# A change to a kernel

A Trainium2 kernel in raw Bass. Each change is traced through the code before it is run; then its result is given, and at the end why.

## The inputs

The reference program's inputs, by name, type and shape:

~~~text
x: float32 [4, 256, 256]
fside_BxS2xS2_0: float32 [4, 256, 256]
ctx_1024: float32 [4, 256, 128]
L0_attn_Wq: float32 [256, 256]
L0_attn_Wk: float32 [256, 256]
L0_attn_Wv: float32 [256, 256]
L0_attn_Wo: float32 [256, 256]
L0_ffn_w_gate: float32 [256, 1024]
L0_ffn_w_up: float32 [256, 1024]
L0_ffn_w_down: float32 [1024, 256]
L1_attn_norm_w: float32 [256]
L1_attn_W_skip: float32 [512, 256]
L1_attn_W_in: float32 [512, 256]
L1_attn_conv_w: float32 [512, 1, 4]
L1_attn_conv_b: float32 [512]
L1_attn_W_d1: float32 [128, 512]
L1_attn_W_d2: float32 [512, 128]
L1_attn_b_d2: float32 [512]
L1_attn_W_Bm: float32 [16, 512]
L1_attn_W_Cm: float32 [16, 512]
L1_attn_A_log: float32 [512, 16]
L1_attn_W_D: float32 [512]
L1_attn_W_out: float32 [256, 512]
L1_xattn_Wq: float32 [128, 128]
L1_xattn_bq: float32 [128]
L1_xattn_Wk: float32 [128, 128]
L1_xattn_bk: float32 [128]
L1_ffn_router_weight: float32 [32, 256]
L1_ffn_w_gate: float32 [32, 256, 96]
L1_ffn_w_up: float32 [32, 256, 96]
L1_ffn_w_down: float32 [32, 96, 256]
L1_ffn_sw_gate: float32 [256, 512]
L1_ffn_sw_up: float32 [256, 512]
L1_ffn_sw_down: float32 [512, 256]
L1_ffn_sgate_w: float32 [256, 1]
~~~

## The kernel

This version passes the check below. Parts that the changes do not touch are left out, as marked.

~~~python
from contextlib import ExitStack, contextmanager
import numpy as np
import concourse.bass as bass
from concourse import mybir
F32 = mybir.dt.float32
BF16 = mybir.dt.bfloat16
F32R = mybir.dt.float32r
ALU = mybir.AluOpType
ACT = mybir.ActivationFunctionType
AX = mybir.AxisListType
P = 128
B, S, D = 4, 256, 256
TT = S // P
KD = D // P
T = B * S
# ... lines 16 to 19 left out
EI, NS, R, KC = 512, 16, 128, 4
KE = EI // P
NX, FX, FSH = 32, 96, 512
NCH = (NX * FX + FSH) // P
SCH = FSH // P
HALF = T // 2
EPS_LN = 1e-5
EPS_Q = 1e-6
QMAX = 127.0
MAGIC = 12582912.0
ROUNDS = 6
TB = 64
NBLK = S // TB
NQ = 4
@contextmanager
def fresh_addresses(nc):
    nc.disable_value_cache = True
    yield
    nc.disable_value_cache = False
class Count:
    def __init__(self, sem, per, lanes=1):
        self.sem, self.steps, self.per = sem, per, per * lanes
    def credit(self, eng, passes=1):
        eng.sem_inc(self.sem, passes * self.per)
    def now(self, eng, i, k, lane=0):
        eng.wait_ge(self.sem, (i + 1) * self.per + lane * self.steps + k + 1)
    def before(self, eng, i, k, lane=0):
        eng.wait_ge(self.sem, i * self.per + lane * self.steps + k + 1)
    def of(self, eng, b, k):
        eng.wait_ge(self.sem, b * self.per + k + 1)
def counts(sems, lanes=1, **per):
    return [Count(sems.new(name), n, lanes) for name, n in per.items()]
def buffers(ctx, nc):
    def sb(name, shape, dt=F32):
        return ctx.enter_context(nc.sbuf_tensor(name, shape, dt))
    def ps(name, banks=1):
        return ctx.enter_context(nc.psum_tensor(name, [P, 512 * banks], F32))
    return sb, ps
class Semaphores:
    def __init__(self, nc):
        self.nc, self.used, self.stale, self.cleared = nc, [], [], []
    def new(self, name):
        self.used.append(self.nc.alloc_semaphore(name))
        return self.used[-1]
    def clear_stale(self, eng):
        for sem in self.stale:
            eng.sem_clear(sem)
        self.cleared, self.stale = self.stale, []
    def next_phase(self):
        for sem in self.cleared:
            self.nc.release_semaphore(sem)
        self.cleared, self.stale, self.used = [], self.stale + self.used, []
class Norm:
    def __init__(self, ctx, nc):
        sb, _ = buffers(ctx, nc)
        self.nc, self.sems = nc, Semaphores(nc)
        self.X = sb("X", [P, B, TT, D])
        self.XN = sb("XN", [P, B, TT, D])
        self.xnT = sb("xnT", [P, KD, T])
        self.stats = sb("ln_stats", [P, B * TT, 6])
        self.mv = sb("ln_mean_var", [P, B * TT, 2])
        self.ve = sb("ln_var_eps", [P, B * TT])
        self.rstd = sb("ln_rstd", [P, B * TT])
        self.mhalf = sb("minus_half", [P, B * TT])
# ... lines 84 to 89 stand in the diff
        sem = lambda n: nc.alloc_semaphore(n)
        self.x_loaded = [sem(f"x{b}_loaded") for b in range(B)]
        self.consts = sem("consts")
        self.stats_ready = sem("ln_stats_ready")
        self.mv_ready = sem("ln_mv_ready")
# ... lines 95 to 100 stand in the diff
        with fresh_addresses(self.nc):
            for h in range(TT):
                eng.bn_stats(self.stats[:, b * TT + h, :], self.X[:, b, h, :]).then_inc(self.stats_ready, 1)
    def aggregate(self, eng, r, b):
        n = B * TT
        for t in range(TT * b, TT * (b + 1)):
            eng.wait_ge(self.stats_ready, r * n + t + 1)
            eng.bn_aggr(self.mv[:, t, :], self.stats[:, t, :]).then_inc(self.mv_ready, 1)
    def scaled(self, eng, r, b):
        eng.wait_ge(self.rstd_ready, r * B + b + 1)
        for t in range(TT * b, TT * (b + 1)):
            eng.tensor_scalar(self.XN[:, b, t % TT, :], self.X[:, b, t % TT, :],
                              self.mv[:, t, 0:1], self.rstd[:, t:t + 1],
                              ALU.subtract, ALU.mult).then_inc(self.xn_ready, 1)
    def vector(self, eng, r, beside=None):
        for b in range(B):
            self.aggregate(eng, r, b)
        if beside is not None:
            beside()
        for b in range(B):
            self.scaled(eng, r, b)
    def rstd_of(self, eng, r, b):
        at = slice(TT * b, TT * (b + 1))
        eng.wait_ge(self.mv_ready, r * B * TT + TT * (b + 1))
        eng.tensor_scalar(self.ve[:, at], self.mv[:, at, 1], EPS_LN, None, ALU.add).then_inc(self.ve_ready, 1)
        eng.wait_ge(self.ve_ready, r * B + b + 1)
        eng.tensor_tensor(self.rstd[:, at], self.ve[:, at], self.mhalf[:, at], ALU.pow).then_inc(self.rstd_ready, 1)
    def gpsimd(self, eng, r, whole=False):
        if not whole:
            for b in range(B):
                self.rstd_of(eng, r, b)
            return
        eng.wait_ge(self.mv_ready, (r + 1) * B * TT)
        eng.tensor_scalar(self.ve[:, :], self.mv[:, :, 1], EPS_LN, None, ALU.add).then_inc(self.ve_ready, B)
        eng.wait_ge(self.ve_ready, (r + 1) * B)
        eng.tensor_tensor(self.rstd[:, :], self.ve[:, :], self.mhalf[:, :], ALU.pow).then_inc(self.rstd_ready, B)
    def turn(self, eng, r, b, bank):
        eng.wait_ge(self.xn_ready, r * B * TT + TT * (b + 1))
        for h in range(TT):
# ... lines 140 to 145 stand in the diff
    def tensor(self, eng, r, banks, src=None, ready=None, per=1):
        src = self.XN if src is None else src
        for b in range(B):
            if ready is None:
                eng.wait_ge(self.xn_ready, r * B * TT + TT * (b + 1))
            else:
                eng.wait_ge(ready, per * (b + 1))
            if b >= 2:
                eng.wait_ge(self.xnT_ready, r * B + b - 1)
            for h in range(TT):
                for k in range(KD):
                    mm = eng.transpose(banks[b % 2][:, k * S + h * P:k * S + (h + 1) * P],
                                       src[:, b, h, k * P:(k + 1) * P], self.ident[:, :])
            mm.then_inc(self.turned, 1)
    def scalar(self, eng, r, banks, scale=None, after=None):
        for b in range(B):
            eng.wait_ge(self.turned, r * B + b + 1)
            if scale is None:
                mm = eng.activation(self.xnT[:, :, b * S:(b + 1) * S],
                                    banks[b % 2][:, :].rearrange("p (k t) -> p k t", k=KD), ACT.Copy)
            else:
                for k in range(KD):
                    mm = eng.activation(self.xnT[:, k, b * S:(b + 1) * S],
                                        banks[b % 2][:, k * S:(k + 1) * S], ACT.Copy, scale=scale[:, k:k + 1])
            mm.then_inc(self.xnT_ready, 1)
            if after is not None:
                after(eng, r, b)
def split_product(eng, out, terms, start=True, stop=True):
    parts = [(a, b) for sh, sl, mh, ml in terms for a, b in ((sh, mh), (sh, ml), (sl, mh))]
    for s, (a, b) in enumerate(parts):
        mm = eng.matmul(out, a, b, start=(start and s == 0), stop=(stop and s == len(parts) - 1), skip_group_check=True)
    return mm
class SplitX:
    def __init__(self, nm, sb, name):
        self.nm = nm
        self.high, self.low = (sb(f"{name}_x_{n}", [P, KD, T], F32R) for n in ("high", "low"))
        self.high_ready, self.low_ready = (nm.sems.new(f"{name}_x_{n}_ready") for n in ("high", "low"))
    def half(self, k, i):
        return tuple(x[:, k, i * HALF:(i + 1) * HALF] for x in (self.high, self.low))
    def scalar(self, eng, r, b):
        if b % 2:
            at = slice((b - 1) * S, (b + 1) * S)
            eng.wait_ge(self.nm.xnT_ready, r * B + b + 1)
            eng.activation(self.high[:, :, at], self.nm.xnT[:, :, at], ACT.Copy).then_inc(self.high_ready, 1)
# ... lines 190 to 193 left out
    def low_of(self, eng, b, bank=None):
        eng.wait_ge(self.high_ready, b + 1)
        at = slice(b * S, (b + 1) * S)
        whole = self.nm.xnT[:, :, at] if bank is None else bank[:, :].rearrange("p (k t) -> p k t", k=KD)
        eng.tensor_tensor(self.low[:, :, at], whole, self.high[:, :, at].bitcast(F32), ALU.subtract).then_inc(self.low_ready, 1)
    def vector(self, eng):
        for i in range(2):
            at = slice(i * HALF, (i + 1) * HALF)
            eng.wait_ge(self.high_ready, i + 1)
            eng.tensor_tensor(self.low[:, :, at], self.nm.xnT[:, :, at], self.high[:, :, at].bitcast(F32),
                              ALU.subtract).then_inc(self.low_ready, 1)
# ... lines 205 to 216 left out
    sb, _ = buffers(ctx, nc)
    return {n: (sb(n, shape), nc.alloc_semaphore(f"{n}_loaded")) for n, shape in shapes}
def load_weights(eng, w, dram):
    for name, (tile, sem) in w.items():
        eng.dma_start(tile[(slice(None),) * len(tile.shape)], dram[name]).then_inc(sem, 16)
def attention(nc, nm, w, split, dram):
    with ExitStack() as ctx:
        sb, ps = buffers(ctx, nc)
        masks = sb("a_part_masks", [P, 1])
        G, GH, QK = HEADS // 4, 4, 2 * HEADS * HD
        STEPS = B * G
# ... lines 228 to 241 left out
        PJ, M, NT = ps("a_proj"), ps("a_m"), ps("a_neg_max_ps")
        sem = lambda n: nm.sems.new(n)
        masks_in, v_ones, zeroed, ones_r = (sem(f"a_{n}") for n in ("masks_in", "v_ones", "zeroed", "ones_r"))
        w_high, w_low = ({e: sem(f"a_{e}_{n}") for e in ("wq", "wk")} for n in ("high", "low"))
# ... lines 246 to 258 left out
        def widen_low(eng, name):
            high, low = wide[name]
# ... lines 261 to 287 left out
        def _(eng):
# ... lines 289 to 300 left out
            def split_share(name, share):
                tiles = w[name][0], split[f"{name}_high"], split[f"{name}_low"]
                n = FF // 2
                if name == "f_down":
                    n = n // P
                    tile, high, low = (a[:, share * n:(share + 1) * n, :] for a in tiles)
                else:
                    tile, high, low = (a[:, :, share * n:(share + 1) * n] for a in tiles)
# ... lines 309 to 320 left out
        def _(eng):
            def project(b, n):
                name, bank = ("wq", "wk")[n % 2], bank_of(b, n)
# ... lines 324 to 481 left out
        def _(eng):
# ... lines 483 to 486 left out
            def parts(b, n):
# ... lines 488 to 490 left out
                bank = bank_of(b, n)[:, :].rearrange("p (a t) -> p a t", a=2)
# ... lines 492 to 520 left out
            def add(b):
# ... lines 522 to 575 left out
        def _(eng):
# ... lines 577 to 593 left out
            def high(b, n):
# ... lines 595 to 611 left out
            def exps(step, j):
                u = GH * step + j
                eng.wait_ge(t_ps, u + 1)
                if step >= 2:
                    eng.wait_ge(pv_ps, step - 1)
                eng.activation(PT[:, step % 2, j, :, :], ST[u % 3][:, :].rearrange("p (c t) -> p c t", c=TT), ACT.Exp).then_inc(ex_r, 1)
# ... lines 618 to 656 left out
def quantised(nc, nm, w, dram):
    with ExitStack() as ctx:
        sb, ps = buffers(ctx, nc)
# ... lines 660 to 758 left out
        def _(eng):
            nm.scalar(eng, 1, K[0])
            nm.load_table(eng, ACT.Silu)
            for l in lanes:
                rs_r.of(eng, l, 0)
                for k in range(KD):
                    eng.activation(OP[:, l, k, :], nm.xnT[:, k, l * S:(l + 1) * S], ACT.Copy,
                                   scale=rs1[:, l, k:k + 1]).then_inc(op_r.sem, 1)
                for k in range(KD):
                    eng.activation(OP[:, l, 2 + k, :], fsT[:, l, k, :], ACT.Copy, scale=s1[:, l, k:k + 1]).then_inc(op_r.sem, 1)
            for l in lanes:
                rsc_r.of(eng, l, 0)
                for r in range(4):
                    tp_r.of(eng, l, r // 2)
                    eng.activation(Q1[:, l, r, :], K[l][r // 2][:, r % 2 * D:(r % 2 + 1) * D], ACT.Copy,
                                   bias=MAGIC, scale=rsc[:, l, r:r + 1]).then_inc(q1_r.sem, 1)
# ... lines 775 to 792 left out
            for l in lanes:
# ... lines 794 to 796 left out
                for r in range(4):
                    eng.activation(Q3[:, l, r, :], K[l][0][:, r * P:(r + 1) * P], ACT.Copy, bias=MAGIC,
                                   scale=rsc2[:, l, r:r + 1]).then_inc(q3_r.sem, 1)
                for r in range(2):
                    eng.activation(diag2[:, l, r, :], nm.ident[:, :], ACT.Copy, scale=sc2[:, l, 2 + r:3 + r]).then_inc(dg2_r.sem, 1)
            for l in lanes:
                b2_r.of(eng, l, 0)
                eng.activation(QT2[:, l, :, :], K[l][0][:, :].rearrange("p (r t) -> p r t", r=4), ACT.Copy,
                               bias=-MAGIC).then_inc(qt2_r.sem, 1)
# ... lines 806 to 810 left out
        def _(eng):
# ... lines 812 to 873 left out
            for l in lanes:
                yy_r.of(eng, l, 0)
                ws_r.of(eng, l, 0)
                for h in range(TT):
                    eng.scalar_tensor_tensor(yd[:, l, h, :], K[l][1][:, h * D:(h + 1) * D], sc2[:, l, h:h + 1], WS[:, l, :],
                                             ALU.mult, ALU.mult).then_inc(y_r.sem, 1)
                y_r.of(eng, l, 1)
                eng.tensor_tensor(nm.X[:, l, :, :], nm.X[:, l, :, :], yd[:, l, :, :], ALU.add).then_inc(x_r.sem, 1)
                x_r.of(eng, l, 0)
                nm.statistics(eng, 2, l)
def sparse(nc, nm, w, dram):
    with ExitStack() as ctx:
        sb, ps = buffers(ctx, nc)
# ... lines 887 to 890 left out
        W2 = sb("s_sums2", [P, 4, HALF], BF16)
        HS = sb("s_kept", [P, 4, HALF])
        HH, HL = (sb(f"s_kept_{n}", [P, 2, 4, HALF], F32R) for n in ("high", "low"))
# ... lines 894 to 897 left out
        NT, STEPS = HALF // P, 4
        g_ps, u_ps, sg_r, ab_r, h_r, c_r, w1_r, w2_r, hs_r, hh_r, hl_r, o_ps, x_added = (
            nm.sems.new(f"s_{n}") for n in ("gate_ps", "up_ps", "silu_r", "abs_r", "h_r", "wins_r", "sums1_r", "sums2_r",
                                            "kept_r", "high_r", "low_r", "down", "x_added"))
        block = ctx.enter_context(nc.Block())
        @block.gpsimd
        def _(eng):
            nm.gpsimd(eng, 2)
            nm.sems.clear_stale(eng)
            for q in range(STEPS):
                for j in range(4):
                    eng.wait_ge(hh_r, 4 * q + j + 1)
                    if q >= 2:
# ... lines 911 to 916 stand in the diff
            def gates(q, j):
                u, at = 4 * q + j, (4 * (q % 2) + j) * P
                if u >= NB:
                    eng.wait_ge(sg_r, u - NB + 1)
                    eng.wait_ge(h_r, u - NB + 1)
                for bank, name, c in ((GP[u % NB], "f_gate", g_ps), (UP[u % NB], "f_up", u_ps)):
                    split_product(eng, bank[:, :], [
                        (w[name + "_high"][:, k, at:at + P], w[name + "_low"][:, k, at:at + P],
                         *x.half(k, q // 2)) for k in range(KD)]).then_inc(c, 1)
            def downs(q):
                for j in range(4):
                    eng.wait_ge(hl_r, 4 * q + j + 1)
                    if q == 0 and j == 0:
                        eng.wait_ge(nm.xnT_ready, 3 * B)
# ... lines 931 to 933 left out
                    for t in range(NT):
                        rows = slice(t * P, (t + 1) * P)
                        mm = split_product(eng, OUT[t // 2][:, (t % 2) * D:(t % 2 + 1) * D], [
# ... lines 937 to 939 left out
            for q in range(STEPS):
                eng.wait_ge(x.low_ready, q // 2 + 1)
# ... lines 942 to 947 left out
        def _(eng):
# ... lines 949 to 955 left out
            for q in range(STEPS):
                for j in range(4):
# ... lines 958 to 967 left out
                    eng.activation(A[:, j, :], H[:, j, :], ACT.Abs).then_inc(ab_r, 1)
            highs(STEPS - 1)
        @block.vector
        def _(eng):
# ... lines 972 to 978 left out
            def add(i):
                eng.wait_ge(o_ps, 2 * i + 2)
                for n in range(2):
                    b = 2 * i + n
                    eng.tensor_tensor(nm.X[:, b, :, :], nm.X[:, b, :, :], OUT[n][:, :].rearrange("p (h f) -> p h f", h=TT),
                                      ALU.add).then_inc(x_added, 1)
# ... lines 985 to 988 left out
            for q in range(STEPS):
                for j in range(4):
# ... lines 991 to 995 left out
                    eng.tensor_tensor(H[:, j, :], SG[:, u % 2, :], UP[u % NB][:, :], ALU.mult).then_inc(h_r, 1)
                    if q == 3 and j == 1:
                        add(0)
# ... lines 999 to 1001 left out
                for j, (a, b) in enumerate(((0, 2), (5, 3), (2, 5), (4, 3))):
                    eng.tensor_tensor(W1[:, j, :], C[:, a, :], C[:, b, :], ALU.add).then_inc(w1_r, 1)
                for j, (a, b, op) in enumerate(((W1[:, 0, :], C[:, 4, :], ALU.add), (W1[:, 1, :], C[:, 0, :], ALU.subtract),
                                                (C[:, 1, :], W1[:, 2, :], ALU.subtract), (W1[:, 3, :], C[:, 1, :], ALU.add))):
                    eng.wait_ge(w1_r, 4 * q + j + 1)
                    eng.tensor_tensor(W2[:, j, :], a, b, op).then_inc(w2_r, 1)
                for j, (least, op) in enumerate(((2.0, ALU.is_ge), (1.0, ALU.is_ge), (0.0, ALU.is_ge), (1.0, ALU.is_le))):
                    eng.wait_ge(w2_r, 4 * q + j + 1)
                    if q:
# ... lines 1011 to 1032 stand in the diff
        norm_w, conv_b, b_d2 = small[:, 0:KD], small[:, KD:KD + KE], small[:, KD + KE:KD + 2 * KE]
        conv_w = small[:, KD + 4 * KE:KD + 4 * KE + KE * KC]
        a_log = small[:, KD + 4 * KE + KE * KC:]
        w_d = small[:, KD + 2 * KE:KD + 3 * KE]
# ... lines 1037 to 1061 stand in the diff
                if i == 0:
                    for m in range(2):
# ... lines 1064 to 1233 stand in the diff
        self.x2, self.gate = sb("m_x2T", [P, KE, T]), sb("m_gateT", [P, KE, T])
        self.delta = sb("m_deltaT", [P, KE, T])
        self.A = sb("m_A", [P, KE * NS])
        self.skip = sb("m_skip_diag", [P, KE, P])
        n = NS // NQ
        rows = sb("m_C", [P, 2, 2, n, S])
        third = w["m_wide"][0][:, :, :, :].rearrange("p a k e -> p (a k e)").rearrange("p (q n t) -> p q n t", q=2, n=n)
        self.C = [rows[:, 0, :, :, :], rows[:, 1, :, :, :], third]
        self.bT = sb("m_bT", [P, B, NQ, NBLK, n])
        self.c_in = [nc.alloc_semaphore(f"m_c_in{i}") for i in range(3)]
        self.c_dram = nc.dram_tensor("c_scratch", (NS, T), F32, kind="Internal").ap()
    def load_c(self, eng, m):
        n, b, half = NS // NQ, m // 2, m % 2
        rows = self.c_dram[2 * half * n:2 * (half + 1) * n, b * S:(b + 1) * S].rearrange("(q n) t -> q n t", q=2)
        eng.dma_start(self.C[m % 3], rows[None, :, :, :].to_broadcast((P, 2, n, S))).then_inc(self.c_in[m % 3], 16)
def scan(nc, nm, w, dram, keep):
    with ExitStack() as ctx:
        sb, ps = buffers(ctx, nc)
        NN = NS // NQ
        UNITS, SLOTS, PAIRS = B * KE * NQ, B * KE, B * KE * NQ // 2
# ... lines 1254 to 1256 left out
        M = sb("m_b_diag", [P, 2, NQ, NBLK, TB * NN], F32R)
# ... lines 1258 to 1268 left out
        sem = lambda n: nm.sems.new(n)
        dec_r, u_r, h_r, p_r, y_r, m_r = (sem(f"m_{n}_r") for n in ("decay", "u", "h", "p", "y", "diag"))
        dx_r, twice_r, high_r, low_r, tp_r = (sem(f"m_{n}") for n in ("dx_r", "dx_twice", "dxT_high", "dxT_low", "dxT_ps_r"))
        yT_r, o_r, x_r, comb_in = (sem(f"m_{n}") for n in ("yT_r", "o_r", "x_r", "comb_in"))
        part_r, whole_r, swapped = (sem(f"m_{n}") for n in ("y_part_r", "y_whole_r", "y_swap_r"))
# ... lines 1274 to 1277 left out
        def _(eng):
            eng.dma_start(comb[:, :], dram["comb"]).then_inc(comb_in, 16)
            keep.load_c(eng, 2)
            for m in range(3, 2 * B):
                b, half = (m - 3) // 2, (m - 3) % 2
# ... lines 1283 to 1285 left out
        def _(eng):
# ... lines 1287 to 1293 left out
            def high(p):
# ... lines 1295 to 1372 left out
        def _(eng):
            def low(p):
# ... lines 1375 to 1384 left out
            def add(b, h):
# ... lines 1386 to 1418 left out
        def _(eng):
            eng.wait_ge(w["m_out"][1], 16)
            def turn(p):
                eng.wait_ge(twice_r, p + 1)
                if p:
                    eng.wait_ge(low_r, p)
                for k in range(NBLK):
                    mm = eng.transpose(TP[:, k * P:(k + 1) * P], twice[:, p % 2, k, :, :].rearrange("p g t -> p (g t)"),
                                       nm.ident[:, :])
                mm.then_inc(tp_r, 1)
# ... lines 1429 to 1455 left out
            def whole(slot):
# ... lines 1457 to 1493 left out
def selective_scan(nc, nm, w, dram):
    with ExitStack() as ctx:
        keep = Keep(ctx, nc, w)
# ... lines 1497 to 1499 left out
def context_attention(nc, nm, w, dram):
    with ExitStack() as ctx:
        sb, ps = buffers(ctx, nc)
# ... lines 1503 to 1507 left out
        LN = [ps(f"c_ln{n}") for n in range(2)]
# ... lines 1509 to 1550 left out
        def _(eng):
            for b in range(B):
                eng.wait_ge(q_ps, b + 1)
                for n in range(2):
                    eng.activation(qkT[:, b, n, :], BANK[b][:, n * S:(n + 1) * S], ACT.Identity,
                                   bias=qk[:, 2 * P + n:2 * P + n + 1]).then_inc(qk_sb, 1)
# ... lines 1557 to 1585 left out
def experts(nc, nm, w, dram, out):
    with ExitStack() as ctx:
        sb, ps = buffers(ctx, nc)
        NT, NR, NW = B * TT, NX + 1, NX + 4
# ... lines 1590 to 1596 left out
        WH, WL = (sb(f"e_weights_{n}", [P, RING, 3 * KD * P], F32R) for n in ("high", "low"))
        x = SplitX(nm, sb, "e")
        AH, AL = (sb(f"e_act_{n}", [P, 2, HALF], F32R) for n in ("high", "low"))
# ... lines 1600 to 1605 left out
        sem = lambda n: nm.sems.new(n)
        lg_r, nmx_r, ev_r, top_r, cut_r, rest_r = (sem(f"e_{n}") for n in ("lg", "nmx", "ev", "top", "cut", "rest"))
        sh0_r, tot_r, rtot_r, sh_r, sht_ps, sht_r, sht_out, done, stored = (
# ... lines 1609 to 1672 left out
        def _(eng):
# ... lines 1674 to 1699 left out
            def chunks(i, slots, first, last):
                for u in range(2 * slots):
# ... lines 1702 to 1710 left out
                    for bank, at, cnt in ((GP[h], 0, g_ps), (UP[h], KD * P, u_ps)):
                        cols = lambda k: slice(at + k * P, at + (k + 1) * P)
# ... lines 1713 to 1726 left out
        def _(eng):
# ... lines 1728 to 1747 left out
            def high(i, u, ac, free):
# ... lines 1749 to 1770 left out
            def low_weights(i, r, first):
                wh_r.now(eng, i, r)
                if r == RING:
                    dn.now(eng, i, 1)
                elif not first:
                    dn.before(eng, i, 2 * r + 1)
                eng.tensor_tensor(WL[:, r % RING, :], W[:, r % RING, :], WH[:, r % RING, :].bitcast(F32), ALU.subtract)\
                   .then_inc(wl_r.sem, 1)
# ... lines 1779 to 1826 left out
        nm = Norm(ctx, nc)
# ... lines 1828 to 1870 left out
        "m_d1": tiles(i["L1_attn_W_d1"].T), "m_d2": c(i["L1_attn_W_d2"].T),
        "m_bc": tiles(np.concatenate([i["L1_attn_W_Bm"], i["L1_attn_W_Cm"]], axis=0).T),
# ... lines 1873 to 1880 left out
    gate = experts(i["L1_ffn_w_gate"], i["L1_ffn_sw_gate"])
# ... lines 1882 to 1898 left out
~~~

## The check

Each version is built for the chip and then run in the instruction-level simulator with its race detector on. The run must end, and the outputs must be finite and agree with the reference within bounds. A version can fail by a data race, a semaphore race, a deadlock, NaN or inf, wrong values, a read of memory that it has not written, or a refusal by the build. The simulator fills memory that was never written with NaN and refuses most reads of bytes that still belong to an earlier tile. The race detector takes semaphore waits and drains, with what follows from them, as order. Queue order serves between TensorE's matmuls and transposes, except in the row-tile case below; on another engine it does not order a compute instruction's write after an earlier compute instruction's read, whatever the distance. It also counts as data races, when nothing orders them, two engines on one PSUM bank and 32-partition quadrant, reads included; two matmuls from different row tiles of one tiling mode into one bank and quadrant; and two Pool instructions in which different Q7 cores both read or both write the same 16 partitions, the cores being counted from each operand's start partition. A wait on an engine's compute instruction covers its earlier compute instructions. Most reads of SBUF or PSUM bytes last written under another tensor's name are refused, padding included.

## Change 1, to the kernel above

~~~diff
--- before.py
+++ after.py
@@ -84,6 +84,8 @@
         self.half = sb("plus_half", [P, B * TT])
         self.warmed = sb("table_results", [P, 4])
         self.warm = 0
+        self.sq, self.ss, self.ms, self.rms = (
+            sb(f"m_{n}", [P, B * TT]) for n in ("rstd_sq", "mean_sq", "mean_sq_eps", "rms"))
         self.recip_w = sb("q_recip_w", [P, B, 3])
         self.ident = sb("identity", [P, P])
         self.ones = sb("ones", [P, P])
@@ -95,6 +97,7 @@
         self.ve_ready = sem("ln_ve_ready")
         self.rstd_ready = sem("ln_rstd_ready")
         self.xn_ready = sem("ln_xn_ready")
+        self.ms_ready, self.rms_ready, self.xr_ready = (sem(f"ln_{n}_ready") for n in ("ms", "rms", "xr"))
         self.turned = sem("ln_turned")
         self.xnT_ready = sem("ln_xnT_ready")
     def statistics(self, eng, r, b):
@@ -140,6 +143,27 @@
             for k in range(KD):
                 mm = eng.transpose(bank[:, k * S + h * P:k * S + (h + 1) * P], self.XN[:, b, h, k * P:(k + 1) * P], self.ident[:, :])
         mm.then_inc(self.turned, 1)
+    def roots(self, eng, part):
+        at, r, done = slice(TT * 2 * part, TT * 2 * (part + 1)), 3, 2 * (part + 1)
+        eng.wait_ge(self.mv_ready, r * B * TT + TT * done)
+        eng.tensor_scalar(self.ve[:, at], self.mv[:, at, 1], EPS_LN, None, ALU.add).then_inc(self.ve_ready, 2)
+        eng.wait_ge(self.ve_ready, r * B + done)
+        eng.tensor_tensor(self.rstd[:, at], self.ve[:, at], self.mhalf[:, at], ALU.pow).then_inc(self.rstd_ready, 2)
+        eng.wait_ge(self.rstd_ready, r * B + done)
+        eng.tensor_tensor(self.sq[:, at], self.rstd[:, at], self.rstd[:, at], ALU.mult).then_inc(self.ms_ready, 1)
+        eng.wait_ge(self.ms_ready, 3 * part + 1)
+        eng.tensor_tensor(self.ss[:, at], self.sq[:, at], self.mv[:, at, 1], ALU.mult).then_inc(self.ms_ready, 1)
+        eng.wait_ge(self.ms_ready, 3 * part + 2)
+        eng.tensor_scalar(self.ms[:, at], self.ss[:, at], EPS_LN, None, ALU.add).then_inc(self.ms_ready, 1)
+        eng.wait_ge(self.ms_ready, 3 * part + 3)
+        eng.tensor_tensor(self.rms[:, at], self.ms[:, at], self.mhalf[:, at], ALU.pow).then_inc(self.rms_ready, 2)
+    def second(self, eng, b):
+        XR = self.xnT[:, :, :].rearrange("p k (b f) -> p (k b) f", b=2).rearrange("p b (h f) -> p b h f", h=TT)
+        eng.wait_ge(self.rms_ready, b + 1)
+        eng.wait_ge(self.xn_ready, 3 * B * TT + TT * (b + 1))
+        for t in range(TT * b, TT * (b + 1)):
+            eng.tensor_scalar(XR[:, b, t % TT, :], self.XN[:, b, t % TT, :], self.rms[:, t:t + 1], None,
+                              ALU.mult).then_inc(self.xr_ready, 1)
     def load_table(self, eng, function):
         self.warm += 1
         eng.activation(self.warmed[:, self.warm - 1:self.warm], self.ones[:, 0:1], function)
@@ -911,6 +935,7 @@
                         eng.wait_ge(o_ps, q - 1)
                     eng.tensor_tensor(HL[:, q % 2, j, :], HS[:, j, :], HH[:, q % 2, j, :].bitcast(F32),
                                       ALU.subtract).then_inc(hl_r, 1)
+            nm.roots(eng, 0)
         @block.tensor
         def _(eng):
             nm.tensor(eng, 2, OUT)
@@ -1011,22 +1036,27 @@
                         eng.wait_ge(hl_r, 4 * q)
                     eng.scalar_tensor_tensor(HS[:, j, :], W2[:, j, :], least, H[:, j, :], op, ALU.mult).then_inc(hs_r, 1)
             statistics(0)
+            for b in range(2):
+                nm.aggregate(eng, 3, b)
+            for b in range(2):
+                nm.scaled(eng, 3, b)
+            for b in range(2):
+                nm.second(eng, b)
             add(1)
             statistics(1)
+            for b in range(2, 4):
+                nm.aggregate(eng, 3, b)
 def scan_inputs(nc, nm, w, dram, keep):
     with ExitStack() as ctx:
         sb, ps = buffers(ctx, nc)
-        NT = B * TT
-        sq, ss, ms, rms = (sb(f"m_{n}", [P, NT]) for n in ("rstd_sq", "mean_sq", "mean_sq_eps", "rms"))
-        XR = sb("m_xr", [P, B, TT, D])
+        XR = nm.xnT[:, :, :].rearrange("p k (b f) -> p (k b) f", b=2).rearrange("p b (h f) -> p b h f", h=TT)
         x = SplitX(nm, sb, "m")
         w_high, w_low = ({name: sb(f"{name}_{n}", [P, KD, EI], F32R) for name in ("m_in", "m_skip")} for n in ("high", "low"))
         w_high_ready, w_low_ready = nm.sems.new("m_w_high"), nm.sems.new("m_w_low")
         cin = sb("m_conv_in", [P, 2, 2, S + KC - 1])
         cv = sb("m_conv", [P, 2, 2, S])
         d1 = sb("m_d1T", [P, HALF])
-        az, lz = sb("m_abs_z", [P, HALF]), sb("m_ln_z", [P, 2, HALF])
-        ez = lambda e: XR[:, e, :, :].rearrange("p h f -> p (h f)")
+        az, ez, lz = sb("m_abs_z", [P, HALF]), sb("m_exp_z", [P, KE, HALF]), sb("m_ln_z", [P, 2, HALF])
         bc = sb("m_bcT", [2 * NS, T])
         b_parts = sb("m_b_parts", [NS, 2 * NBLK, 2, TB], F32R)
         small = w["m_small"][0]
@@ -1037,25 +1067,22 @@
         IN, SK = [ps(f"m_in{n}") for n in range(2)], [ps(f"m_skip{n}") for n in range(2)]
         D2 = [ps(f"m_d2_{n}") for n in range(2)]
         D1, BC = ps("m_d1_ps"), ps("m_bc_ps")
+        LN = (D2[0], D2[1], D1, BC)
         sem = lambda n: nm.sems.new(n)
-        ms_ready, rms_ready, xr_ready = sem("m_ms"), sem("m_rms_r"), sem("m_xr_r")
-        a_ready, padded, bc_out = sem("m_a"), sem("m_pad"), sem("m_bc_out")
-        (in_ps, sk_ps, d1_ps, d2_ps, bc_ps, cin_r, x2_r, gt_r, d1_r, bc_r, az_r, ez_r, lz_r, cv_r, tap_r, rz_r,
-         dl_r, bh_r, bl_r, bt_ps, bt_r) = cs = counts(
-            nm.sems, m_in_ps=4, m_sk_ps=4, m_d1p=1, m_d2p=4, m_bcp=1, m_cin_r=4, m_x2_r=4, m_gt_r=4, m_d1r=1,
-            m_bc_r=1, m_az_r=4, m_ez_r=4, m_lz_r=4, m_cv_r=4, m_tap_r=12, m_rz_r=4, m_dl_r=4,
-            m_b_high=1, m_b_low=1, m_bT_ps=1, m_bT_r=2)
-        pe = [in_ps, sk_ps, d1_ps, d2_ps, bc_ps, bt_ps]
-        act = [cin_r, x2_r, gt_r, d1_r, bc_r, az_r, ez_r, lz_r, bh_r, bt_r]
+        xr_turned, a_ready, padded, bc_out = (sem(f"m_{n}") for n in ("xr_turned", "a", "pad", "bc_out"))
+        in_ps, sk_ps, d1_ps, d2_ps, bc_ps, bt_ps = (sem(f"m_{n}_ps") for n in ("in", "sk", "d1", "d2", "bc", "bT"))
+        cin_r, gt_r, cv_r, tap_r, x2_r, d1_r, bc_r, bh_r, bl_r, bt_r = (
+            sem(f"m_{n}_r") for n in ("cin", "gate", "conv", "tap", "x2", "d1", "bc", "b_high", "b_low", "bT"))
+        az_r, ez_r, rz_r, lz_r, dl_r = (sem(f"m_{n}_r") for n in ("abs", "exp", "relu", "ln", "delta"))
         block = ctx.enter_context(nc.Block())
         def half(t, e, i):
-            return t[:, e, bass.ds(i * HALF, HALF)]
+            return t[:, e, i * HALF:(i + 1) * HALF]
         def b_rows(i):
-            return bc[0:NS, bass.ds(i * HALF, HALF)].rearrange("p (k t) -> p k t", t=TB)
+            return bc[0:NS, i * HALF:(i + 1) * HALF].rearrange("p (k t) -> p k t", t=TB)
         @block.sync
         def _(eng):
             for i in range(2):
-                bc_r.now(eng, i, 0)
+                eng.wait_ge(bc_r, i + 1)
                 at = slice(i * HALF, (i + 1) * HALF)
                 eng.dma_start(keep.c_dram[:, at], bc[NS:2 * NS, at]).then_inc(bc_out, 16)
                 eng.wait_ge(bc_out, 16 * (i + 1))
@@ -1064,170 +1091,239 @@
                         keep.load_c(eng, m)
         @block.gpsimd
         def _(eng):
+            nm.roots(eng, 1)
             eng.memset(cin[:, :, :, 0:KC - 1], 0.0).then_inc(padded, 1)
-            nm.gpsimd(eng, 3, whole=True)
-            eng.wait_ge(nm.rstd_ready, 4 * B)
-            eng.tensor_tensor(sq[:, :], nm.rstd[:, :], nm.rstd[:, :], ALU.mult).then_inc(ms_ready, 1)
-            eng.wait_ge(ms_ready, 1)
-            eng.tensor_tensor(ss[:, :], sq[:, :], nm.mv[:, :, 1], ALU.mult).then_inc(ms_ready, 1)
-            eng.wait_ge(ms_ready, 2)
-            eng.tensor_scalar(ms[:, :], ss[:, :], EPS_LN, None, ALU.add).then_inc(ms_ready, 1)
-            eng.wait_ge(ms_ready, 3)
-            eng.tensor_tensor(rms[:, :], ms[:, :], nm.mhalf[:, :], ALU.pow).then_inc(rms_ready, 1)
-            d1_r.now(eng, 0, 0)
-            eng.wait_ge(nm.xn_ready, 4 * NT)
+            nm.sems.clear_stale(eng)
+            eng.wait_ge(d1_r, 1)
+            eng.wait_ge(nm.xn_ready, 4 * B * TT)
             eng.tensor_tensor(nm.X[:, :, :, :], nm.X[:, :, :, :], nm.XN[:, :, :, :], ALU.add)
-            nm.sems.clear_stale(eng)
         @block.tensor
         def _(eng):
-            for c in pe:
-                c.credit(eng)
-            nm.tensor(eng, 3, D2, XR, xr_ready, TT)
-            for name in ("m_d1", "m_d2", "m_bc"):
-                eng.wait_ge(w[name][1], 16)
-            eng.wait_ge(w_low_ready, 2)
-            with eng.Fori(0, 2) as i:
-                eng.wait_ge(x.low_ready, i + 1)
+            def turn(b):
+                eng.wait_ge(nm.xr_ready, TT * (b + 1))
+                for h in range(TT):
+                    for k in range(KD):
+                        mm = eng.transpose(LN[b][:, k * S + h * P:k * S + (h + 1) * P], XR[:, b, h, k * P:(k + 1) * P],
+                                           nm.ident[:, :])
+                mm.then_inc(xr_turned, 1)
+            def gates(i, e):
+                u, cols = KE * i + e, slice(e * P, (e + 1) * P)
+                eng.wait_ge(x.low_ready, 2 * i + 2)
+                for n, (bank, name, out, used) in enumerate(((IN[e % 2], "m_in", in_ps, cin_r), (SK[e % 2], "m_skip", sk_ps, gt_r))):
+                    eng.wait_ge(w_low_ready, n + 1)
+                    if u >= 2:
+                        eng.wait_ge(used, u - 1)
+                    split_product(eng, bank[:, :], [
+                        (w_high[name][:, k, cols], w_low[name][:, k, cols], x.half(k, i)[0], x.half(k, i)[1])
+                        for k in range(KD)]).then_inc(out, 1)
+            def delta_in(i):
+                if i:
+                    eng.wait_ge(d1_r, i)
                 for e in range(KE):
-                    for bank, name, out_c, used in ((IN[e % 2], "m_in", in_ps, cin_r), (SK[e % 2], "m_skip", sk_ps, gt_r)):
-                        (used.now(eng, i, e - 2) if e >= 2 else used.before(eng, i, e + 2))
-                        cols = slice(e * P, (e + 1) * P)
-                        split_product(eng, bank[:, :], [
-                            (w_high[name][:, k, cols], w_low[name][:, k, cols], half(x.high, k, i), half(x.low, k, i))
-                            for k in range(KD)]).then_inc(out_c.sem, 1)
-            with eng.Fori(0, 2) as i:
-                d1_r.before(eng, i, 0)
+                    eng.wait_ge(x2_r, KE * i + e + 1)
+                    mm = eng.matmul(D1[:, :], w["m_d1"][0][:, e, :], half(keep.x2, e, i), start=(e == 0), stop=(e == KE - 1))
+                mm.then_inc(d1_ps, 1)
+            def states(i, lo, hi):
+                if i and lo == 0:
+                    eng.wait_ge(bt_r, 2 * i)
+                for e in range(lo, hi):
+                    eng.wait_ge(x2_r, KE * i + e + 1)
+                    mm = eng.matmul(BC[0:2 * NS, :], w["m_bc"][0][:, e, :], half(keep.x2, e, i), start=(e == 0),
+                                    stop=(e == KE - 1))
+                if hi == KE:
+                    mm.then_inc(bc_ps, 1)
+            def delta_out(i):
+                eng.wait_ge(d1_r, i + 1)
                 for e in range(KE):
-                    x2_r.now(eng, i, e)
-                    mm = eng.matmul(D1[:, :], w["m_d1"][0][:, e, :], half(keep.x2, e, i), start=(e == 0), stop=(e == KE - 1))
-                mm.then_inc(d1_ps.sem, 1)
-                bt_r.before(eng, i, 1)
-                for e in range(KE):
-                    with fresh_addresses(nc):
-                        mm = eng.matmul(BC[0:2 * NS, :], w["m_bc"][0][:, e, :], half(keep.x2, e, i), start=(e == 0),
-                                        stop=(e == KE - 1))
-                mm.then_inc(bc_ps.sem, 1)
-                d1_r.now(eng, i, 0)
-                for e in range(KE):
-                    if e >= 2:
-                        az_r.now(eng, i, e - 2)
-                        rz_r.now(eng, i, e - 2)
-                    else:
-                        az_r.before(eng, i, e + 2)
-                        rz_r.before(eng, i, e + 2)
-                    if e == KE - 1:
-                        bc_r.now(eng, i, 0)
-                        bl_r.now(eng, i, 0)
+                    u = KE * i + e
+                    if u >= 2:
+                        eng.wait_ge(az_r, u - 1)
+                        eng.wait_ge(rz_r, u - 1)
                     eng.matmul(D2[e % 2][:, :], w["m_d2"][0][:, e * P:(e + 1) * P], d1[:, :], start=True,
-                               stop=True).then_inc(d2_ps.sem, 1)
+                               stop=True).then_inc(d2_ps, 1)
+            def turn_b(i):
+                eng.wait_ge(bc_r, i + 1)
+                eng.wait_ge(bl_r, i + 1)
                 for k in range(2 * NBLK):
                     mm = eng.transpose(BC[:, k * NS:(k + 1) * NS],
                                        b_parts[:, k, :, :].bitcast(F32).rearrange("p g t -> p (g t)"), nm.ident[0:NS, 0:NS])
-                mm.then_inc(bt_ps.sem, 1)
+                mm.then_inc(bt_ps, 1)
+            turn(0)
+            turn(1)
+            gates(0, 0)
+            turn(2)
+            gates(0, 1)
+            turn(3)
+            gates(0, 2)
+            gates(0, 3)
+            gates(1, 0)
+            gates(1, 1)
+            for name in ("m_d1", "m_d2", "m_bc"):
+                eng.wait_ge(w[name][1], 16)
+            delta_in(0)
+            states(0, 0, KE)
+            gates(1, 2)
+            gates(1, 3)
+            turn_b(0)
+            delta_out(0)
+            delta_in(1)
+            states(1, 0, 2)
+            delta_out(1)
+            states(1, 2, KE)
+            turn_b(1)
         @block.scalar
         def _(eng):
-            for c in act:
-                c.credit(eng)
+            def x_high(b):
+                eng.wait_ge(xr_turned, b + 1)
+                for k in range(KD):
+                    op = eng.activation(x.high[:, k, b * S:(b + 1) * S], LN[b][:, k * S:(k + 1) * S], ACT.Copy,
+                                        scale=norm_w[:, k:k + 1])
+                op.then_inc(x.high_ready, 1)
+            def gate(u):
+                i, e = u // KE, u % KE
+                eng.wait_ge(in_ps, u + 1)
+                if u >= 2:
+                    eng.wait_ge(cv_r, u - 1)
+                eng.activation(cin[:, e % 2, :, KC - 1:], IN[e % 2][:, :].rearrange("p (b t) -> p b t", b=2),
+                               ACT.Copy).then_inc(cin_r, 1)
+                eng.wait_ge(sk_ps, u + 1)
+                eng.activation(half(keep.gate, e, i), SK[e % 2][:, :], ACT.Silu).then_inc(gt_r, 1)
+            def convolved(u):
+                i, e = u // KE, u % KE
+                eng.wait_ge(cv_r, u + 1)
+                eng.activation(half(keep.x2, e, i), cv[:, e % 2, :, :].rearrange("p b t -> p (b t)"),
+                               ACT.Silu, bias=conv_b[:, e:e + 1]).then_inc(x2_r, 1)
+            def keep_d1(i):
+                eng.wait_ge(d1_ps, i + 1)
+                if i:
+                    eng.wait_ge(d2_ps, KE * i)
+                eng.activation(d1[:, :], D1[:, :], ACT.Copy).then_inc(d1_r, 1)
+            def keep_bc(i):
+                eng.wait_ge(bc_ps, i + 1)
+                eng.activation(bc[:, i * HALF:(i + 1) * HALF], BC[0:2 * NS, :], ACT.Copy).then_inc(bc_r, 1)
+                eng.wait_ge(bc_r, i + 1)
+                if i:
+                    eng.wait_ge(bt_ps, i)
+                eng.activation(b_parts[:, :, 0, :], b_rows(i), ACT.Copy).then_inc(bh_r, 1)
+            def keep_bt(i):
+                eng.wait_ge(bt_ps, i + 1)
+                for n in range(2):
+                    turned = BC[:, n * NBLK * NS:(n + 1) * NBLK * NS].rearrange("p (k q n) -> p q k n", k=NBLK, q=NQ)
+                    eng.activation(keep.bT[:, 2 * i + n, :, :, :], turned, ACT.Copy).then_inc(bt_r, 1)
+            def exps(i):
+                for e in range(KE):
+                    u = KE * i + e
+                    eng.wait_ge(d2_ps, u + 1)
+                    if u:
+                        eng.wait_ge(ez_r, u)
+                    eng.activation(az[:, :], D2[e % 2][:, :], ACT.Abs, bias=b_d2[:, e:e + 1]).then_inc(az_r, 1)
+                    eng.wait_ge(az_r, u + 1)
+                    if i:
+                        eng.wait_ge(lz_r, KE * (i - 1) + e + 1)
+                    eng.activation(ez[:, e, :], az[:, :], ACT.Exp, scale=-1.0).then_inc(ez_r, 1)
+            def logs(i):
+                for e in range(KE):
+                    u = KE * i + e
+                    eng.wait_ge(ez_r, u + 1)
+                    if u >= 2:
+                        eng.wait_ge(dl_r, u - 1)
+                    eng.activation(lz[:, e % 2, :], ez[:, e, :], ACT.Ln, bias=1.0).then_inc(lz_r, 1)
             eng.wait_ge(w["m_wide"][1], 16)
+            eng.wait_ge(w["m_small"][1], 16)
             for n, name in enumerate(("m_in", "m_skip")):
                 eng.activation(w_high[name][:, :, :], w["m_wide"][0][:, n, :, :], ACT.Copy).then_inc(w_high_ready, 1)
-            eng.wait_ge(w["m_small"][1], 16)
+                x_high(n)
+            nm.load_table(eng, ACT.Silu)
+            gate(0)
+            x_high(2)
+            gate(1)
+            convolved(0)
+            x_high(3)
+            for u in range(2, KE + 2):
+                gate(u)
+                convolved(u - 1)
+            convolved(KE + 1)
+            keep_d1(0)
+            keep_bc(0)
+            gate(KE + 2)
+            gate(KE + 3)
+            convolved(KE + 2)
+            convolved(KE + 3)
+            keep_bt(0)
+            exps(0)
             eng.activation(keep.A[:, :], a_log, ACT.Exp).then_inc(a_ready, 1)
+            keep_d1(1)
+            logs(0)
             for e in range(KE):
                 eng.activation(keep.skip[:, e, :], nm.ident[:, :], ACT.Copy, scale=w_d[:, e:e + 1])
-            nm.scalar(eng, 3, D2, norm_w, after=x.scalar)
-            nm.load_table(eng, ACT.Silu)
-            with eng.Fori(0, 2) as i:
-                for e in range(KE):
-                    in_ps.now(eng, i, e)
-                    (cv_r.now(eng, i, e - 2) if e >= 2 else cv_r.before(eng, i, e + 2))
-                    eng.activation(cin[:, e % 2, :, KC - 1:], IN[e % 2][:, :].rearrange("p (b t) -> p b t", b=2),
-                                   ACT.Copy).then_inc(cin_r.sem, 1)
-                    sk_ps.now(eng, i, e)
-                    eng.activation(half(keep.gate, e, i), SK[e % 2][:, :], ACT.Silu).then_inc(gt_r.sem, 1)
-                    if e:
-                        cv_r.now(eng, i, e - 1)
-                        eng.activation(half(keep.x2, e - 1, i), cv[:, (e - 1) % 2, :, :].rearrange("p b t -> p (b t)"),
-                                       ACT.Silu, bias=conv_b[:, e - 1:e]).then_inc(x2_r.sem, 1)
-                cv_r.now(eng, i, KE - 1)
-                eng.activation(half(keep.x2, KE - 1, i), cv[:, (KE - 1) % 2, :, :].rearrange("p b t -> p (b t)"),
-                               ACT.Silu, bias=conv_b[:, KE - 1:KE]).then_inc(x2_r.sem, 1)
-            with eng.Fori(0, 2) as i:
-                d1_ps.now(eng, i, 0)
-                d2_ps.before(eng, i, 3)
-                eng.activation(d1[:, :], D1[:, :], ACT.Copy).then_inc(d1_r.sem, 1)
-                bc_ps.now(eng, i, 0)
-                eng.activation(bc[:, bass.ds(i * HALF, HALF)], BC[0:2 * NS, :], ACT.Copy).then_inc(bc_r.sem, 1)
-                bc_r.now(eng, i, 0)
-                bt_ps.before(eng, i, 0)
-                with fresh_addresses(nc):
-                    eng.activation(b_parts[:, :, 0, :], b_rows(i), ACT.Copy).then_inc(bh_r.sem, 1)
-                for e in range(KE):
-                    d2_ps.now(eng, i, e)
-                    (ez_r.now(eng, i, e - 1) if e else ez_r.before(eng, i, KE - 1))
-                    eng.activation(az[:, :], D2[e % 2][:, :], ACT.Abs, bias=b_d2[:, e:e + 1]).then_inc(az_r.sem, 1)
-                    az_r.now(eng, i, e)
-                    lz_r.before(eng, i, e)
-                    eng.activation(ez(e), az[:, :], ACT.Exp, scale=-1.0).then_inc(ez_r.sem, 1)
-                for e in range(KE):
-                    ez_r.now(eng, i, e)
-                    (dl_r.now(eng, i, e - 2) if e >= 2 else dl_r.before(eng, i, e + 2))
-                    eng.activation(lz[:, e % 2, :], ez(e), ACT.Ln, bias=1.0).then_inc(lz_r.sem, 1)
-                bt_ps.now(eng, i, 0)
-                for n in range(2):
-                    turned = BC[:, n * NBLK * NS:(n + 1) * NBLK * NS].rearrange("p (k q n) -> p q k n", k=NBLK, q=NQ)
-                    with fresh_addresses(nc):
-                        eng.activation(keep.bT[:, bass.ds(2 * i + n, 1), :, :, :].rearrange("p a q k n -> p (a q) k n"), turned,
-                                       ACT.Copy).then_inc(bt_r.sem, 1)
+            exps(1)
+            keep_bc(1)
+            logs(1)
+            keep_bt(1)
         @block.vector
         def _(eng):
-            for c in cs:
-                if c not in pe + act:
-                    c.credit(eng)
             def low_weights(n, name):
                 eng.wait_ge(w_high_ready, n + 1)
                 eng.tensor_tensor(w_low[name][:, :, :], w["m_wide"][0][:, n, :, :], w_high[name][:, :, :].bitcast(F32),
                                   ALU.subtract).then_inc(w_low_ready, 1)
-            nm.vector(eng, 3, beside=lambda: low_weights(0, "m_in"))
-            eng.wait_ge(rms_ready, 1)
-            for t in range(NT):
-                eng.wait_ge(nm.xn_ready, 3 * NT + t + 1)
-                eng.tensor_scalar(XR[:, t // TT, t % TT, :], nm.XN[:, t // TT, t % TT, :], rms[:, t:t + 1], None,
-                                  ALU.mult).then_inc(xr_ready, 1)
+            def x_low(b):
+                eng.wait_ge(x.high_ready, b + 1)
+                at = slice(b * S, (b + 1) * S)
+                for k in range(KD):
+                    op = eng.scalar_tensor_tensor(x.low[:, k, at], LN[b][:, k * S:(k + 1) * S], norm_w[:, k:k + 1],
+                                                  x.high[:, k, at].bitcast(F32), ALU.mult, ALU.subtract)
+                op.then_inc(x.low_ready, 1)
+            def convolution(u):
+                i, e = u // KE, u % KE
+                eng.wait_ge(cin_r, u + 1)
+                if u >= 2:
+                    eng.wait_ge(x2_r, u - 1)
+                eng.tensor_scalar(cv[:, e % 2, :, :], cin[:, e % 2, :, 0:S], conv_w[:, e * KC:e * KC + 1], None,
+                                  ALU.mult).then_inc(tap_r, 1)
+                for q in range(1, KC):
+                    eng.wait_ge(tap_r, 3 * u + q)
+                    eng.scalar_tensor_tensor(cv[:, e % 2, :, :], cin[:, e % 2, :, q:q + S],
+                                             conv_w[:, e * KC + q:e * KC + q + 1], cv[:, e % 2, :, :],
+                                             ALU.mult, ALU.add).then_inc(cv_r if q == KC - 1 else tap_r, 1)
+            def b_low(i):
+                eng.wait_ge(bh_r, i + 1)
+                eng.tensor_tensor(b_parts[:, :, 1, :], b_rows(i), b_parts[:, :, 0, :].bitcast(F32), ALU.subtract).then_inc(bl_r, 1)
+            def relu_z(i):
+                for e in range(KE):
+                    eng.wait_ge(d2_ps, KE * i + e + 1)
+                    eng.wait_ge(az_r, KE * i + e + 1)
+                    eng.tensor_scalar(half(keep.delta, e, i), D2[e % 2][:, :], b_d2[:, e:e + 1], 0.0, ALU.add, ALU.max)\
+                       .then_inc(rz_r, 1)
+            def delta(i):
+                for e in range(KE):
+                    eng.wait_ge(lz_r, KE * i + e + 1)
+                    eng.wait_ge(rz_r, KE * i + e + 1)
+                    eng.tensor_tensor(half(keep.delta, e, i), half(keep.delta, e, i), lz[:, e % 2, :], ALU.add).then_inc(dl_r, 1)
+            low_weights(0, "m_in")
+            for b in (2, 3):
+                nm.scaled(eng, 3, b)
+            x_low(0)
             low_weights(1, "m_skip")
-            x.vector(eng)
+            x_low(1)
+            nm.second(eng, 2)
+            nm.second(eng, 3)
             eng.wait_ge(padded, 1)
+            convolution(0)
+            x_low(2)
+            convolution(1)
+            x_low(3)
+            for u in range(2, KE + 2):
+                convolution(u)
+            b_low(0)
+            convolution(KE + 2)
+            convolution(KE + 3)
+            relu_z(0)
             eng.wait_ge(a_ready, 1)
             eng.tensor_scalar(keep.A[:, :], keep.A[:, :], -1.0, None, ALU.mult).then_inc(a_ready, 1)
-            def relu_z(i, e):
-                d2_ps.now(eng, i, e)
-                az_r.now(eng, i, e)
-                eng.tensor_scalar(half(keep.delta, e, i), D2[e % 2][:, :], b_d2[:, e:e + 1], 0.0, ALU.add, ALU.max)\
-                   .then_inc(rz_r.sem, 1)
-            def delta(i, e):
-                lz_r.now(eng, i, e)
-                rz_r.now(eng, i, e)
-                eng.tensor_tensor(half(keep.delta, e, i), half(keep.delta, e, i), lz[:, e % 2, :], ALU.add).then_inc(dl_r.sem, 1)
-            with eng.Fori(0, 2) as i:
-                for e in range(KE):
-                    cin_r.now(eng, i, e)
-                    (x2_r.now(eng, i, e - 2) if e >= 2 else x2_r.before(eng, i, e + 2))
-                    eng.tensor_scalar(cv[:, e % 2, :, :], cin[:, e % 2, :, 0:S], conv_w[:, e * KC:e * KC + 1], None,
-                                      ALU.mult).then_inc(tap_r.sem, 1)
-                    for q in range(1, KC):
-                        tap_r.now(eng, i, 3 * e + q - 1)
-                        eng.scalar_tensor_tensor(cv[:, e % 2, :, :], cin[:, e % 2, :, q:q + S],
-                                                 conv_w[:, e * KC + q:e * KC + q + 1], cv[:, e % 2, :, :],
-                                                 ALU.mult, ALU.add).then_inc((cv_r if q == KC - 1 else tap_r).sem, 1)
-            with eng.Fori(0, 2) as i:
-                bh_r.now(eng, i, 0)
-                with fresh_addresses(nc):
-                    eng.tensor_tensor(b_parts[:, :, 1, :], b_rows(i), b_parts[:, :, 0, :].bitcast(F32),
-                                      ALU.subtract).then_inc(bl_r.sem, 1)
-                for e in range(KE):
-                    relu_z(i, e)
-                for e in range(KE):
-                    delta(i, e)
+            delta(0)
+            relu_z(1)
+            b_low(1)
+            delta(1)
 class Keep:
     def __init__(self, ctx, nc, w):
         sb, _ = buffers(ctx, nc)
~~~

### Trace

1. The hunks, in order.
 - Norm gains `sq, ss, ms, rms` ([P, 8] each) and the semaphores `ms_ready, rms_ready, xr_ready`.
 - Norm gains `roots` (Pool) and `second` (Vector, writing `xnT` through the view XR).
 - Sparse, Pool: `nm.roots(eng, 0)` after the HL loop.
 - Sparse, Vector: aggregate, `scaled` and `second` for b 0 and 1 before `add(1)`; aggregate for b 2 and 3 after `statistics(1)`.
 - `scan_inputs`: XR becomes a view of `xnT`, `ez` gets its own buffer, and `LN = (D2[0], D2[1], D1, BC)`.
 - The loops are unrolled and plain semaphores replace Count. `nm.tensor(eng, 3, ...)`, `nm.scalar(eng, 3, ...)`, `nm.gpsimd(eng, 3, whole=True)` and `nm.vector(eng, 3, ...)` are removed. `clear_stale` moves earlier.

2. Shapes and space. `xnT` is [P, 2, 1024]. The first rearrange gives [P, 4, 512] and the second [P, 4, 2, 256], so b = 0 is k 0, columns 0 to 511. The 8 KiB `m_xr` goes and `ez` adds 4·512·4 = 8 KiB. Growth is negligible.

3. Does `second` in sparse overwrite `xnT` under a reader? The readers are the SplitX high copy on Scalar and the low subtract on Vector. Tensor waits `x.low_ready` before its gates, and Vector then passes `o_ps` in `add(0)`, so all those reads are complete. Closed.

4. Can sparse stall? Vector's `scaled(3, 0)` waits `rstd_ready` 13. `roots(0)` waits `mv_ready` 24 + 4 = 28, which aggregates 0 and 1 supply (4 bn_aggr), and raises `rstd_ready` from 12 to 14. Pool reaches `roots(0)` after its last HL, which needs HH from Scalar and HS from Vector work issued before `statistics(0)`. `second` waits `rms_ready` 1 and 2, and gets 2. `ms_ready` runs 1, 2, 3, then 4, 5, 6 for part 1. No cycle.

5. Rewritten `mv` and `rstd` columns. Vector has waited for `rstd_ready` of round 2 before it rewrites `mv`, so Pool's reads are over. Its own scaled reads are covered by `xn_ready`, Tensor's work, and the later waits on it. Pool writes `rstd` only after `mv_ready` 28, which Vector signals after those reads. Ordered.

6. `scan_inputs`, the start. Vector: low_weights(0), scaled 2 and 3 (`rstd_ready` 15 and 16 from `roots(1)`, now 16), x_low(0), low_weights(1), x_low(1), second 2 and 3. Scalar: w_high 0, x_high(0), w_high 1, x_high(1). Tensor: turn 0 and 1 need `xr_ready` 2 and 4, raised in sparse; gates(0,0) needs `low_ready` 2 and `w_low_ready` 2; turn(2) needs 6. Each has its producer earlier. `x_low` takes one PSUM input (LN), an SBUF pointer scalar and an SBUF second input, which is legal for VectorE.

7. Middle trip. gates(1,0) has u = 4, waits `cin_r` 3, `gt_r` 3 and `low_ready` 4. Scalar's loop u = 2..5 runs gate(u) then convolved(u−1); convolution(u) needs `cin_r` u+1 and `x2_r` u−1. convolution(2) needs `x2_r` 1 from convolved(0), already issued. The tap count is 3 per u and the wait 3u + q matches.

8. Are the LN banks reused too early? D1 is next written in delta_in(0), after gates(1,0) waited `low_ready` 4, so x_low(2) has read it. BC likewise, and D2 later still. Scalar's x_high(b) and Vector's x_low(b) on one bank are separated by `high_ready` b+1. No two engines share a bank unordered.

9. Last trips. delta_out(1) needs `az_r` and `rz_r` up to 6, supplied by exps(1) and relu_z(1). relu_z(1) follows delta(0), which needs logs(0), issued before exps(1). keep_bc(1) needs states(1, 2, 4), issued after delta_out(1). b_low(1) needs `bh_r` 2 from keep_bc(1), then logs(1), delta(1), keep_bt(1). This phase ends. `b_parts` is rewritten after `bt_ps` 1, and `az`, `ez`, `lz` have their `ez_r`, `lz_r`, `dl_r` waits.

10. What did the removed calls leave behind? Norm's counters last the whole kernel and their thresholds include the round. `ve_ready` and `rstd_ready` get 2 + 2 = 4 in round 3, `xn_ready` 8, `mv_ready` 8: all match. But `nm.tensor(eng, 3, ...)` also did `mm.then_inc(self.turned, 1)` four times, and `nm.scalar(eng, 3, ...)` did `mm.then_inc(self.xnT_ready, 1)` four times. The new turn increments `xr_turned` and x_high increments `x.high_ready`. No added line credits `turned` or `xnT_ready`.

11. Is that deficit met later? After sparse `turned` stands at 12, as sparse's own wait r·B + b + 1 with r = 2 implies, and the wait `nm.xnT_ready, 3 * B` puts that counter at 12. Both stay at 12 through `scan_inputs`, where the earlier code reached 16. The next norm round is r = 4, since `xn_ready` must continue at 4·8. Norm's methods for that round wait `self.turned, r * B + b + 1`, that is 17 at b = 0, and `xnT_ready, r * B + b - 1`, 17 at b = 2. Four more turns bring `turned` to 16 at most, so 17 is never reached.

12. Which consumers exist is in part left out. `context_attention` declares `LN = [ps(f"c_ln{n}") for n in range(2)]`, a pair as in `banks[b % 2]`, and experts makes a SplitX, whose printed `scalar` waits `xnT_ready` with r. Their calls are not printed. In the earlier code any wait that told round 4's turn apart from round 3's had to ask for 17 or more.

13. Weighing. Within sparse and `scan_inputs` every new access closes, the riskiest being `second` over `xnT`, closed by `low_ready` through `o_ps`. The unreplaced increments of `turned` and `xnT_ready` remain: on every schedule a later round using Norm's counters would wait for ever. The forecast is a hang in the phase after the scan, with doubt only over whether the unprinted phases use private counters.

Verdict before the run: it deadlocks (chance of passing: 30 in 100).

### Result

The version deadlocked.

~~~text
DeadlockException: Deadlock detected!
simulate(): machine quiescent with 33 timeline(s) still parked — deadlock:
  core 0 I-7231: parked on SemWait { wait: SyncWait { sync_type: semaphore, id: 114, ant_name: Some("ln_xnT_ready"), wait_mode: sem_ge_imm, wait_value: Some(17), wait_reg: None }, receive_overhead_ns: 29 }
  core 0 I-7309: parked on SemWait { wait: SyncWait { sync_type: semaphore, id: 113, ant_name: Some("ln_turned"), wait_mode: sem_ge_imm, wait_value: Some(17), wait_reg: None }, receive_overhead_ns: 8 }
[cut]
~~~

## Trying a fix

Steps 10 and 11 found it: `ln_turned` (id 113) and `ln_xnT_ready` (id 114) are both parked at 17 = 4·4 + 1, yet each enters round 4 at 12. The repair makes the new transposes and `x_high` signal through Norm's counters, supplying 13 to 16.

~~~diff
--- before.py
+++ after.py
@@ -1070,5 +1070,5 @@
         LN = (D2[0], D2[1], D1, BC)
         sem = lambda n: nm.sems.new(n)
-        xr_turned, a_ready, padded, bc_out = (sem(f"m_{n}") for n in ("xr_turned", "a", "pad", "bc_out"))
+        a_ready, padded, bc_out = (sem(f"m_{n}") for n in ("a", "pad", "bc_out"))
         in_ps, sk_ps, d1_ps, d2_ps, bc_ps, bt_ps = (sem(f"m_{n}_ps") for n in ("in", "sk", "d1", "d2", "bc", "bT"))
         cin_r, gt_r, cv_r, tap_r, x2_r, d1_r, bc_r, bh_r, bl_r, bt_r = (
@@ -1106,5 +1106,5 @@
                         mm = eng.transpose(LN[b][:, k * S + h * P:k * S + (h + 1) * P], XR[:, b, h, k * P:(k + 1) * P],
                                            nm.ident[:, :])
-                mm.then_inc(xr_turned, 1)
+                mm.then_inc(nm.turned, 1)
             def gates(i, e):
                 u, cols = KE * i + e, slice(e * P, (e + 1) * P)
@@ -1175,9 +1175,9 @@
         def _(eng):
             def x_high(b):
-                eng.wait_ge(xr_turned, b + 1)
+                eng.wait_ge(nm.turned, 3 * B + b + 1)
                 for k in range(KD):
                     op = eng.activation(x.high[:, k, b * S:(b + 1) * S], LN[b][:, k * S:(k + 1) * S], ACT.Copy,
                                         scale=norm_w[:, k:k + 1])
-                op.then_inc(x.high_ready, 1)
+                op.then_inc(nm.xnT_ready, 1)
             def gate(u):
                 i, e = u // KE, u % KE
@@ -1268,5 +1268,5 @@
                                   ALU.subtract).then_inc(w_low_ready, 1)
             def x_low(b):
-                eng.wait_ge(x.high_ready, b + 1)
+                eng.wait_ge(nm.xnT_ready, 3 * B + b + 1)
                 at = slice(b * S, (b + 1) * S)
                 for k in range(KD):
~~~

Both counters go from 12 to 16 in `scan_inputs`, so round 4's first increments reach 17. The local waits move to 13 through 16 and keep the same producers and order. Scalar's increments follow Tensor's `turned` increments, hence Tensor's earlier wait for 12. `x.high_ready` becomes idle, a risk only if a left-out line waits for it. A race in later phases that the hang hid remains possible. Chance of passing: 85 in 100.

The patched version passed the check.

The pass confirms that the uncredited `turned` and `xnT_ready` were the whole of what this check found; the patched version was not run on a chip. The patch cures the fault: both counters are credited four times where the work is done. The waits in `x_high` and `x_low` keep their producers, and the later waits for 17 get back the four increments that they count on. It gives up no overlap. `x.high_ready` stays allocated with nothing in `scan_inputs` raising it or waiting for it.

## Why change 1 failed

A counter that lasts the whole kernel, with thresholds that contain the round, as in `eng.wait_ge(self.turned, r * B + b + 1)`, needs its B increments in every round. Before the change `nm.tensor(eng, 3, ...)` and `nm.scalar(eng, 3, ...)` supplied them. The code's arithmetic decides the case. A chip would hang too: the Trainium skill's page on debugging hangs lists an unsatisfiable set of semaphore waits as a cause.

The trace in hindsight. Steps 10 and 11 decided it. The 16 in step 11 is a ceiling; by the printed waits `turned` stops at 14, since the turn for b = 2 parks first. The message settles step 13's doubt, that unprinted phases might use private counters, because both parked waits name Norm's own semaphores. Step 11's r = 4 was inferred from `xn_ready`, as the calls are left out; the value 17 fits it. Steps 3 to 9 close what the patched version keeps, and its pass agrees with them in the simulator.

To carry over. When a change replaces a call that belongs to a counted round by hand-written code with its own semaphores, list every long-lived counter the old call incremented and check that something still credits each one before the next round's thresholds, or that those thresholds are changed to match.
